# A change to a kernel

A Trainium2 kernel in raw Bass. Each change is traced through the code before it is run; then its result is given, and at the end why.

## The inputs

From the reference program:

~~~python
kernel_name = 'mk_decoder_postln_d1_seqx_r8_15dea4'
~~~

The reference program's inputs, by name, type and shape:

~~~text
x: float32 [32, 56, 128]
ctx_1024: float32 [32, 1500, 128]
L0_attn_Wq: float32 [128, 128]
L0_attn_Wk: float32 [128, 128]
L0_attn_Wv: float32 [128, 128]
L0_attn_Wo: float32 [128, 128]
L0_attn_bo: float32 [128]
L0_attn_proj: float32 [16, 32, 8]
L0_xattn_w_sim: float32 [384]
L0_xattn_b_sim: float32 [1]
L0_xattn_W_qv: float32 [512, 128]
L0_xattn_b_qv: float32 [128]
L0_ffn_Wr1: float32 [128, 64]
L0_ffn_br1: float32 [64]
L0_ffn_ln_scale: float32 [64]
L0_ffn_ln_bias: float32 [64]
L0_ffn_Wr2: float32 [64, 8]
L0_ffn_br2: float32 [8]
L0_ffn_W1: float32 [8, 128, 1024]
L0_ffn_b1: float32 [8, 1024]
L0_ffn_W2: float32 [8, 512, 128]
L0_ffn_b2: float32 [8, 128]
~~~

## The kernel

This version passes the check below. Parts that the changes do not touch are left out, as marked.

~~~python
from contextlib import ExitStack
import concourse.bass as bass
from concourse import mybir
F32 = mybir.dt.float32
BF16 = mybir.dt.bfloat16
I32 = mybir.dt.int32
U32 = mybir.dt.uint32
ALU = mybir.AluOpType
ACT = mybir.ActivationFunctionType
AX = mybir.AxisListType
P = 128
HALF = 64
def tiles(eng, count, ring, body, head=4):
    turns = (count - head - ring) // ring
    for t in range(head):
        body(t, t % ring)
    if turns > 0:
        with eng.Fori(head, head + ring * (turns - 1) + 1, ring) as t0:
            for k in range(ring):
                body(t0 + k, (head + k) % ring)
    for t in range(head + ring * max(turns, 0), count):
        body(t, t % ring)
def before(t, n):
    return isinstance(t, int) and t < n
def build(nc, a, out):
    B, T, D = a["x"].shape
    J = a["ctx_1024"].shape[1]
    H, DK, M = 16, 8, 32
    HM = H * M
    PAIRS = B // 2
    CH = 12
    JP = J // CH
    CG = 4
    NG = CH // CG
    W = CG * JP
    QT = 4
    QW = QT * P
    CR = 4
    E = a["L0_ffn_W1"].shape[0]
    R1 = D // 2
    F = a["L0_ffn_W2"].shape[1]
    FT = F // P
    NT = PAIRS * P
    FULL = B * T // P
    KT = 2 * B * T // P + E - 1
    assert (D, T, J, JP * CH) == (P, 56, 1500, J) and JP <= P and B * T % P == 0
    accd = [nc.dram_tensor(f"accumulated{i}", (NT, D), F32, kind="Internal").ap() for i in range(2)]
    x2d = nc.dram_tensor("x2_rows", (NT, D + E), F32, kind="Internal").ap()
    with ExitStack() as ctx:
        def sb(name, shape, dt=F32):
            return ctx.enter_context(nc.sbuf_tensor(name, shape, dt))
        def sem(name):
            return ctx.enter_context(nc.semaphore(name))
        PS = ctx.enter_context(nc.psum_tensor("PS", [P, 8, 512], F32))
        ident = sb("ident", [P, P])
# ... lines 56 to 114 left out
        cxT = turned[:, :].rearrange("p (u b j) -> p u b j", u=2, b=2)
        mid = sb("mid", [P, J + NG * 4 * P])
        ex = mid[:, 0:J]
        etT = mid[:, J:].rearrange("p (g c i) -> p g c i", g=NG, c=CG)
# ... lines 119 to 121 left out
        m3 = sb("m3", [P, NG])
        nm = sb("nm", [P, 2, 1])
        s3 = sb("s3", [P, 2, NG])
# ... lines 125 to 132 left out
        halves = sb("halves", [P, 2])
# ... lines 134 to 218 left out
        def over_tiles(v):
            return v[:, :].unsqueeze(1).broadcast_to([P, QT, R1])
        NC = 2 * PAIRS // 4
# ... lines 222 to 230 left out
        psC = PS[:, 0:2, 0:W]
        psS = PS[:, 2:5, 0:W]
        psE = PS[:, 5:7, :]
        psO = PS[:, 7, 0:P]
        psX = PS[:, 0:6:5, 0:P]
        def experts(eng, first, count=1):
            return nc.values_load_multi_w_load_instructions(
                eki[0:1, bass.ds(first, count)], engines=[eng.engine], min_val=0, max_val=E - 1,
                skip_runtime_bounds_check_because="they are counted from 0 up and cut off at E - 1 when computed")[1]
        FIRST = [(projT[:, :], a["projT"]), (wqk[:, 0, :], a["L0_attn_Wq"]), (wqk[:, 1, :], a["L0_attn_Wk"])]
        CONSTS = [
# ... lines 242 to 244 left out
        LATE = [
# ... lines 246 to 257 left out
        ATTENTION_CONSTS = 12
        POOL_CONSTS = 22
# ... lines 260 to 265 left out
            def load_x(t, k):
                if not before(t, 2):
                    sp.wait_ge(a_feat, t - 1)
                    sp.wait_ge(a_xb, t - 1)
                sp.dma_start(xT[:, k, :].rearrange("p (b i) -> p b i", b=2)[:, :, 0:T],
                             a["xT"][:, t, :, :]).then_inc(xT_loaded[k], 16)
                for b in range(2):
                    sp.dma_start(xn_in[b * HALF:b * HALF + T, k, :], a["x"][2 * t + b]).then_inc(x_loaded[k], 16)
            def load_ctx(p, k):
                if not before(p, CR):
                    sp.wait_ge(b_pv, p - CR + 1)
                cut = JP // 16 * 16
                for b in range(2):
                    src = a["ctx_1024"][2 * p + b].rearrange("(p c) d -> p c d", c=CH)
                    sp.dma_start(cx[0:cut, k, b], src[0:cut]).then_inc(ctx_loaded[k], 16)
                    sp.dma_start(cx[cut:JP, k, b], src[cut:JP]).then_inc(ctx_loaded[k], 16)
# ... lines 282 to 322 left out
        def _(pool):
# ... lines 324 to 359 left out
            def attention(t, k):
                x = k % 2
                pool.wait_ge(x_loaded[x], 16 * (t - x) + 32)
                if not before(t, 4):
                    pool.wait_ge(a_res, t - 3)
                pool.tensor_tensor(xb[:, k], xn_in[:, x], bo_b[:, :], ALU.add).then_inc(a_xb, 1)
                if not before(t, 1):
                    key_epsilon(t - 1, 1 - x)
            def key_epsilon(t, x):
                pool.wait_ge(a_exp, t + 1)
                pool.tensor_tensor(phi[:, x, HM:2 * HM], phi[:, x, HM:2 * HM], eps6[:, :].broadcast_to([P, HM]),
                                   ALU.add).then_inc(a_phi, 1)
            tiles(pool, PAIRS, 4, attention)
            key_epsilon(PAIRS - 1, 1)
            def products(p):
                pool.wait_ge(b_hqT, p + 1)
                pool.tensor_tensor(x3[:, p], xnT[:, p], hqT[:, p], ALU.mult).then_inc(h_x3, 1)
            def cross(p, k):
                pool.wait_ge(b_xn, p + 1)
                pool.tensor_copy(rows[:, p], xn[:, k % 2]).then_inc(b_rows, 1)
                pool.wait_ge(b_nm, p + 1)
                pool.wait_ge(b_rs, p + 1)
                pool.tensor_tensor(rm_all[:, bass.ds(p, 1)], rs[:, k % 2], nm[:, k % 2], ALU.subtract).then_inc(b_rm, 1)
                if not before(p, 1):
                    products(p - 1)
# ... lines 385 to 415 left out
            def copy_gather_index(k, u):
                if not before(k, 2):
                    pool.wait_ge(gathered[u], 8 * (k - u))
                pool.tensor_copy(gs[:, u], gidx[:, bass.ds(k, 1)]).then_inc(f_gs, 1)
            def copy_scatter_index(k, u):
                if before(k, 1):
                    pool.wait_ge(r_index, 2)
                if not before(k, 2):
                    pool.wait_ge(added[u], 8 * (k - u))
                pool.tensor_copy(ss[:, u], sidx[:, bass.ds(k, 1)]).then_inc(f_ss, 1)
            LAG = 5
            def gather(k, u):
                pool.wait_ge(f_gs, k + 1)
                if not before(k, 2):
                    pool.wait_ge(f_X, k - 1)
                    pool.wait_ge(f_gk, k - 1)
                if not before(k, LAG):
                    copy_scatter_index(k - LAG, (u - LAG) % 2)
                pool.indirect_dma_start(xg[:, u], None, x2d, bass.IndirectOffsetOnAxis(ap=gs[:, u], axis=0),
                                        bounds_check=top_row, oob_is_err=False).then_inc(gathered[u], 16)
            def scatter(k, u, last=False):
                pool.wait_ge(f_ys, k + 1)
                pool.wait_ge(f_ss, k + 1)
                if not last:
                    copy_gather_index(k + LAG + 1, (u + LAG + 1) % 2)
                pool.indirect_dma_start(accd[u], bass.IndirectOffsetOnAxis(ap=ss[:, u], axis=0), ys[:, u], None,
                                        bounds_check=top_row, oob_is_err=False, compute_op=ALU.add).then_inc(added[u], 16)
            def expert_tile(k, u, last=False):
                gather(k, u)
                if before(k, LAG):
                    copy_gather_index(k + 1, 1 - u)
                else:
                    scatter(k - LAG, (u - LAG) % 2, last)
# ... lines 449 to 463 left out
        def _(act):
# ... lines 465 to 468 left out
            def features(t, k):
                act.wait_ge(a_sub, 2 * t + 2)
                act.activation(phi[:, k], phi[:, k], ACT.Exp).then_inc(a_exp, 1)
            def phT_copy(t, k):
                act.wait_ge(a_phT, t + 1)
                if not before(t, 2):
                    act.wait_ge(a_num, t - 1)
                act.activation(phT[:, k], psT, ACT.Identity, bias=eps6[:, :]).then_inc(a_phTs, 1)
            def mT_copy(t, k):
                act.wait_ge(a_mT, t + 1)
                if not before(t, 2):
                    act.wait_ge(a_wo, t - 1)
                act.activation(mgT[:, k], psW[:, 0:P], ACT.Copy).then_inc(a_mTs, 1)
            def attention(t, k):
                if not before(t, 3):
# ... lines 484 to 490 left out
                for b in range(2):
                    rows = slice(b * HALF, (b + 1) * HALF)
                    act.activation(vv[rows, k, :, b, :, 0:DK],
                                   psQ[rows, 2 * P:3 * P].rearrange("p (g h d) -> p g h d", g=4, h=4),
                                   ACT.Copy).then_inc(a_v, 1)
                if not before(t, 1):
                    features(t - 1, 1 - k)
# ... lines 498 to 502 left out
            def ready_table(function):
                act.activation(spare[:, :], eps6[:, :], function)
            def deviations(n, first, end):
                act.wait_ge(ln_ag, n)
                act.activation(rstd[:, first:end], mv[:, first:end, 1], ACT.Sqrt, bias=eps5[:, :]).then_inc(ln_sd, 1)
            def turned_x(p):
                act.wait_ge(b_XT, p + 1)
                act.activation(xnT[:, p], psO, ACT.Copy).then_inc(b_xnT, 1)
            def turned_ctx(p, u, first=0, end=3):
                for g in range(first, end):
                    act.wait_ge(b_T, 6 * p + g + 1)
                    if g == 0 and not before(p, 2):
                        act.wait_ge(b_S, NG * (p - 1))
                    act.activation(cxT[:, u, 0, g * W:(g + 1) * W], psC[:, g % 2], ACT.Copy).then_inc(b_evA, 1)
            def hq_turned(p):
                act.wait_ge(b_HT, p + 1)
                act.activation(hqT[:, p], psO, ACT.Copy).then_inc(b_hqT, 1)
            def cross(p, k, last=False):
                u = k % 2
                if not last:
                    turned_ctx(p + 1, 1 - u, 0, 1)
                if not before(p, 1):
                    hq_turned(p - 1)
                if not last:
                    turned_ctx(p + 1, 1 - u, 1, 3)
                act.wait_ge(b_nm, p + 1)
                if not before(p, 2):
                    act.wait_ge(b_sum, p - 1)
                for g in range(NG):
                    if not before(p, 1):
                        act.wait_ge(b_ET, NG * (p - 1) + g + 1)
                    act.activation(ex[:, g * W:(g + 1) * W], psS[:, g], ACT.Exp, bias=nm[:, u],
                                   accum_out=s3[:, u, g:g + 1]).then_inc(b_exp, 1)
                if not last:
                    turned_x(p + 1)
                act.wait_ge(b_ET, NG * p + 2)
                if not before(p, 1):
                    act.wait_ge(b_pv, p)
                act.activation(etT[0:JP, 1], psE[0:JP, 1].rearrange("p (c i) -> p c i", c=CG),
                               ACT.Copy).then_inc(b_etA, 1)
                act.wait_ge(b_pv, p + 1)
                act.wait_ge(b_rz, p + 1)
                if not before(p, 1):
                    act.wait_ge(b_HT, p)
                act.activation(hq[:, :], psO, ACT.Copy, scale=rz[:, u]).then_inc(b_hq, 1)
            mT_copy(PAIRS - 2, 0)
            act.wait_ge(pool_consts, POOL_CONSTS)
            turned_ctx(0, 0)
            mT_copy(PAIRS - 1, 1)
            deviations(1, 0, PAIRS)
            ready_table(ACT.Exp)
            turned_x(0)
            for p in range(CR):
                cross(p, p)
            with act.Fori(CR, PAIRS - 2 * CR + 1, CR) as p0:
                for k in range(CR):
                    cross(p0 + k, k)
            for p in range(PAIRS - CR, PAIRS):
                cross(p, p % CR, last=(p == PAIRS - 1))
            hq_turned(PAIRS - 1)
            act.wait_ge(h_tr, 1)
            act.activation(rT[:, :, :], PS[0:PAIRS, 6, 0:P].rearrange("p (u i) -> p u i", u=2), ACT.Copy).then_inc(h_cp, 1)
            act.wait_ge(h_sub, 1)
            act.activation(ba[:, :, 0:T], rT[:, :, 0:T], ACT.Exp).then_inc(h_ex, 1)
            def deviations_z(q):
                part = slice(q * QT, (q + 1) * QT)
                act.wait_ge(ln_ag, q + 2)
                act.activation(rstd[:, part], mv[:, part, 1], ACT.Sqrt, bias=eps5[:, :]).then_inc(ln_sd, 1)
            def x2_rows(q):
                act.wait_ge(ln_sh, q + 1)
                for t in range(q * QT, (q + 1) * QT):
                    last = act.activation(x2[:, t], PS[:, 4 + q, t % QT * P:(t % QT + 1) * P], ACT.Identity,
                                          bias=shift[:, t:t + 1], scale=rstd[:, t:t + 1])
                last.then_inc(d_xn, 1)
            def x2_turned(q):
                act.wait_ge(d_T, q + 1)
                if q >= 2:
                    act.wait_ge(d_h, q - 1)
                act.activation(x2s[:, q % 2], PS[:, q, :], ACT.Copy).then_inc(d_cp, 1)
            def squares(q):
                part = slice(q * QT, (q + 1) * QT)
                act.wait_ge(r_hc, q + 1)
                act.activation(rt1[:, part], rt0[:, part], ACT.Square).then_inc(r_sq, 1)
            def deviations_h(q):
                part = slice(q * QT, (q + 1) * QT)
                act.wait_ge(r_vs, q + 1)
                act.activation(rstat[:, 1, part], rstat[:, 1, part], ACT.Sqrt, bias=eps6[:, :],
                               scale=1.0 / R1).then_inc(r_sd, 1)
# ... lines 591 to 616 left out
            for i in range(2):
                act.wait_ge(r_T, i + 1)
                act.activation(hrT[:, i * QT:(i + 1) * QT].rearrange("p q n -> p (q n)"), PS[:, i, :],
                               ACT.Copy).then_inc(r_Tc, 1)
            act.wait_ge(r_dif, 1)
            act.activation(pw[:, 1], pw[:, 0], ACT.Exp).then_inc(r_exp, 1)
            ready_table(ACT.Gelu_apprx_tanh)
            def rows_turned(k, u):
                act.wait_ge(f_X, k + 1)
                if not before(k, 2):
                    act.wait_ge(f_H1, k - 1)
                act.activation(xgT[:, u], psX[:, u], ACT.Copy).then_inc(f_xT, 1)
            def gate_weights(k, u, e):
                if not before(k, 2):
                    act.wait_ge(f_H2, k - 1)
                act.activation(w1t[:, u, F:2 * F], w1s[:, e, F:2 * F], ACT.Copy).then_inc(f_wA, 1)
            def gelus(k, u, e):
                act.wait_ge(f_H2, k + 1)
                if not before(k, 2):
                    act.wait_ge(f_g, k - 1)
                for c in range(FT):
                    last = act.activation(g2[:, u, c * P:(c + 1) * P], PS[:, 2 + 2 * u, c * P:(c + 1) * P],
                                          ACT.Gelu_apprx_tanh, bias=b1c[:, bass.ds(e * 2 * FT + FT + c, 1)])
                last.then_inc(f_ge, 1)
            def expert_tile(k, u, last=False):
                if last:
                    gelus(k, u, *experts(act, k))
                    return
                this, following = experts(act, k, 2)
                rows_turned(k + 1, 1 - u)
                gate_weights(k + 1, 1 - u, following)
                gelus(k, u, this)
# ... lines 649 to 655 left out
            def last_rows(q):
                act.wait_ge(ln_sh, q + 5)
                for t in range(q * QT + QT // 2, (q + 1) * QT):
                    last = act.activation(wide[:, 0, t], x2[:, t], ACT.Identity, bias=shift[:, t:t + 1], scale=rstd[:, t:t + 1])
                last.then_inc(o_y, 1)
# ... lines 661 to 666 left out
        def _(pe):
# ... lines 668 to 690 left out
            def numerators(t, k):
                pe.wait_ge(a_phTs, t + 1)
                pe.wait_ge(a_kvm, t + 1)
                if not before(t, 1):
                    pe.wait_ge(a_mg, t)
                for g in range(4):
                    for b in range(2):
                        last = pe.matmul(psN[b * HALF:(b + 1) * HALF, g * 36:g * 36 + 36],
                                         phT[:, k, g * P + b * HALF:g * P + (b + 1) * HALF],
                                         kvs[:, k, g, b], start=True, stop=True)
                last.then_inc(a_num, 1)
            def turn_merged(t, k):
                pe.wait_ge(a_mg, t + 1)
                if not before(t, 1):
                    pe.wait_ge(a_res, t)
                pe.transpose(psW[:, 0:P], mg[:, k], ident[:, :]).then_inc(a_mT, 1)
            def out_projection(t, k):
                pe.wait_ge(a_mTs, t + 1)
                pe.matmul(psW[:, P:2 * P], mgT[:, k], woT[:, :], start=True, stop=True).then_inc(a_wo, 1)
# ... lines 710 to 729 left out
            def turn_x(p, u):
                pe.wait_ge(b_xn, p + 1)
                if not before(p, 2):
                    pe.wait_ge(b_hqT, p - 1)
                pe.transpose(psO, xn[:, u], ident[:, :]).then_inc(b_XT, 1)
            def turn_ctx(p, k, g):
                if g == 0:
                    pe.wait_ge(ctx_loaded[k], 16 * (p - k) + 64)
                if g >= 2 or not before(p, 1):
                    q, n = (p, g - 2) if g >= 2 else (p - 1, g + 4)
                    pe.wait_ge(b_evA if n < 3 else b_evD, 3 * q + n % 3 + 1)
                for c in range(CG):
                    last = pe.transpose(psC[:, g % 2, c * JP:(c + 1) * JP], cx[0:JP, k, g // 3, (g % 3) * CG + c],
                                        ident[0:JP, 0:JP])
                last.then_inc(b_T, 1)
            def turn_exp(p, g):
                pe.wait_ge(b_exp, NG * p + g + 1)
                if g == 2:
                    pe.wait_ge(b_etD, 2 * p + 1)
                elif not before(p, 1):
                    pe.wait_ge(b_etD, 2 * p) if g == 0 else pe.wait_ge(b_etA, p)
                for c in range(CG):
                    j = g * W + c * JP
                    last = pe.transpose(psE[0:JP, g % 2, c * P:(c + 1) * P], ex[:, j:j + JP], ident[:, :])
                last.then_inc(b_ET, 1)
            def values(p, k, g):
                if g == 1:
                    pe.wait_ge(b_etA, p + 1)
                else:
                    pe.wait_ge(b_etD, 2 * p + 1 + g // 2)
                for c in range(CG):
                    for b in range(2):
                        last = pe.matmul(psO[b * HALF:(b + 1) * HALF], etT[0:JP, g, c, b * HALF:(b + 1) * HALF],
                                         cx[0:JP, k, b, g * CG + c], start=(g == 0 and c == 0),
                                         stop=(g == NG - 1 and c == CG - 1), skip_group_check=True)
                if g == NG - 1:
                    last.then_inc(b_pv, 1)
            def turn_hq(p):
                pe.wait_ge(b_hq, p + 1)
                pe.transpose(psO, hq[:, :], ident[:, :]).then_inc(b_HT, 1)
            def similarities(p, u, g):
                if not before(p, 1):
                    pe.wait_ge(b_exp, NG * (p - 1) + g + 1)
                for b in range(2):
                    last = pe.matmul(psS[b * HALF:(b + 1) * HALF, g], xw[:, u, b * HALF:(b + 1) * HALF],
                                     cxT[:, u, b, g * W:(g + 1) * W], start=True, stop=True)
                last.then_inc(b_S, 1)
            def cross(p, k, last=False):
                u, n = k % 2, (k + 1) % CR
                pe.wait_ge(b_xw, p + 1)
                pe.wait_ge(b_evA, 3 * p + 3)
                pe.wait_ge(b_evD, 3 * p + 3)
                if not last:
                    turn_ctx(p + 1, n, 0)
                similarities(p, u, 0)
                if not before(p, 1):
                    turn_hq(p - 1)
                similarities(p, u, 1)
                if not last:
                    turn_ctx(p + 1, n, 1)
                similarities(p, u, 2)
                if not last:
                    for g in range(2, 5):
                        turn_ctx(p + 1, n, g)
                    turn_x(p + 1, 1 - u)
                turn_exp(p, 0)
                if not last:
                    turn_ctx(p + 1, n, 5)
                turn_exp(p, 1)
                if last:
                    pe.wait_ge(b_hqT, p)
                else:
                    pe.wait_ge(b_xnT, p + 2)
                values(p, k, 0)
                turn_exp(p, 2)
                values(p, k, 1)
                values(p, k, 2)
            tiles(pe, PAIRS, 2, attention)
            out_projection(PAIRS - 3, 1)
            numerators(PAIRS - 2, 0)
            kv_and_turn(PAIRS - 1, 1)
# ... lines 811 to 822 left out
            pe.wait_ge(a_res, PAIRS)
            pe.wait_ge(a_sq, PAIRS)
            turn_x(0, 0)
            for p in range(CR):
                cross(p, p)
            with pe.Fori(CR, PAIRS - 2 * CR + 1, CR) as p0:
                for k in range(CR):
                    cross(p0 + k, k)
            for p in range(PAIRS - CR, PAIRS):
                cross(p, p % CR, last=(p == PAIRS - 1))
            turn_hq(PAIRS - 1)
            pe.wait_ge(b_rm, PAIRS)
            pe.wait_ge(b_etA, PAIRS)
            pe.transpose(PS[0:PAIRS, 6, 0:P], rm_all[:, :], ident[:, :]).then_inc(h_tr, 1)
            def product(q, parts):
                part = slice(q * QT, (q + 1) * QT)
                for i, x in parts:
                    last = pe.matmul(PS[:, q, :], wqv[:, i], x[:, part].rearrange("p t i -> p (t i)"), start=(i == 0),
                                     stop=(i == 3))
                return last
            def heads(q):
                for t in range(q * QT, (q + 1) * QT):
                    last = pe.matmul(PS[:, 4 + q, t % QT * 2:t % QT * 2 + 2], rows[:, t], wcol[:, t], start=True, stop=True)
                last.then_inc(h_head, 1)
            def with_heads(q):
                pe.wait_ge(h_x4, q + 1)
                product(q, [(3, x4)]).then_inc(c_mm, 1)
            def turn_z(q):
                pe.wait_ge(c_z, q + 1)
                for k in range(QT):
                    last = pe.transpose(PS[:, 4 + q, k * P:(k + 1) * P], zT[:, q % 2, k * P:(k + 1) * P], ident[:, :])
                last.then_inc(c_T, 1)
            def turn_x2(q):
                pe.wait_ge(d_xn, q + 1)
                for k in range(QT):
                    last = pe.transpose(PS[:, q, k * P:(k + 1) * P], x2[:, q * QT + k], ident[:, :])
                last.then_inc(d_T, 1)
            def router(q):
                pe.wait_ge(d_cp, q + 1)
                for k in range(QT):
                    last = pe.matmul(PS[:, 4 + q, k * R1:(k + 1) * R1], x2s[:, q % 2, k * P:(k + 1) * P], wr1[:, :],
                                     start=True, stop=True)
                last.then_inc(d_h, 1)
# ... lines 866 to 868 left out
            pe.transpose(PS[:, 6, 0:PAIRS], ba[:, :, :].rearrange("p u i -> p (u i)"),
                         ident[0:PAIRS, 0:PAIRS]).then_inc(h_wT, 1)
            product(1, [(0, xnT)])
            pe.wait_ge(h_wcol, 1)
# ... lines 873 to 923 left out
            def turn_rows(k, u):
                pe.wait_ge(gathered[u], 8 * (k - u) + 16)
                if not before(k, 2):
                    pe.wait_ge(f_xT, k - 1)
                pe.transpose(psX[:, u], xg[:, u, 0:D], ident[:, :]).then_inc(f_X, 1)
            def up(k, u):
                pe.wait_ge(f_xT, k + 1)
# ... lines 931 to 939 left out
            def down(k, u, e):
                pe.wait_ge(f_g, k + 1)
                if not before(k, 2):
                    pe.wait_ge(f_yb, k - 1)
                for f in range(FT):
                    last = pe.matmul(PS[:, 6 + u, 0:P], gg[:, u, f * P:(f + 1) * P], w2s[:, e, f, :],
                                     start=(f == 0), stop=(f == FT - 1))
                last.then_inc(f_Y, 1)
            def expert_tile(k, u, last=False):
                if not last:
                    turn_rows(k + 1, 1 - u)
                up(k, u)
                if not before(k, 1):
                    down(k - 1, 1 - u, *experts(pe, k - 1))
# ... lines 954 to 960 left out
        def _(dve):
            steps = [0]
            def link(ins):
                steps[0] += 1
                ins.then_inc(chain, 1)
                dve.wait_ge(chain, steps[0])
# ... lines 967 to 974 left out
            def keep_kv(t, k):
                dve.wait_ge(a_kv, t + 1)
                if not before(t, 2):
                    dve.wait_ge(a_num, t - 1)
                dve.tensor_tensor(kvs[:, k].rearrange("p g b c -> p (g b c)"), PS[:, 4, 0:2 * H * (DK + 1)],
                                  kvmask[:, :, :, :, :].rearrange("p g b h c -> p (g b h c)"), ALU.mult).then_inc(a_kvm, 1)
            def merged(t, k):
                dve.wait_ge(a_num, t + 1)
                dve.tensor_scalar(den[:, k], num[:, :, DK], M * 1e-6, None, ALU.add).then_inc(a_dn, 1)
                dve.wait_ge(a_dn, t + 1)
                dve.reciprocal(rden[:, k], den[:, k]).then_inc(a_rc, 1)
                dve.wait_ge(a_rc, t + 1)
                if not before(t, 2):
                    dve.wait_ge(a_mT, t - 1)
                dve.tensor_tensor(mg[:, k].rearrange("p (h d) -> p h d", h=H), num[:, :, 0:DK],
                                  rden[:, k].unsqueeze(2).broadcast_to([P, H, DK]), ALU.mult).then_inc(a_mg, 1)
            def residual(t, k):
                dve.wait_ge(a_wo, t + 1)
                dve.wait_ge(a_xb, t + 1)
                dve.tensor_tensor(res[:, t], psW[:, P:2 * P], xb[:, k], ALU.add).then_inc(a_res, 1)
                dve.wait_ge(a_res, t + 1)
                dve.bn_stats(st[:, t], res[:, t]).then_inc(a_st, 1)
            def attention(t, r):
# ... lines 998 to 1001 left out
                if not before(t, 2):
                    dve.wait_ge(a_c, t - 1)
                dve.tensor_reduce(nr[:, k], sq[:, k].rearrange("p (h d) -> p h d", d=DK), AX.X, ALU.add).then_inc(a_nrm, 1)
                for i, ready in enumerate((a_featQ, a_feat)):
                    dve.wait_ge(ready, t + 1)
                    dve.tensor_reduce(mx[:, k, i * H:(i + 1) * H], feat[:, i * H:(i + 1) * H], AX.X,
                                      ALU.max).then_inc(a_max, 1)
                if not before(t, 2):
                    merged(t - 2, k)
# ... lines 1011 to 1021 left out
                if not before(t, 1):
                    keep_kv(t - 1, 1 - k)
            def moments(first, end):
                for t in range(first, end):
                    last = dve.bn_aggr(mv[:, t], st[:, t])
                return last
            def inverse_deviations(n, first, end):
                dve.wait_ge(ln_sd, n)
                link(dve.reciprocal(rstd[:, first:end], rstd[:, first:end]))
            def norm1(p, u):
                if not before(p, 2):
                    dve.wait_ge(b_XT, p - 1)
                    dve.wait_ge(b_rows, p - 1)
                dve.tensor_scalar(xn[:, u], res[:, p], mv[:, p, 0:1], rstd[:, bass.ds(p, 1)], ALU.subtract,
                                  ALU.mult).then_inc(b_xn, 1)
            def row_term(p, u):
                dve.wait_ge(b_xn, p + 1)
                if not before(p, 2):
                    dve.wait_ge(b_rm, p - 1)
                if not before(p, 1):
                    dve.wait_ge(b_rs, p)
                dve.scalar_tensor_tensor(out=tmpr[:, :], in0=xn[:, u], scalar=1.0, in1=w1_b[:, :], op0=ALU.mult,
                                         op1=ALU.mult, accum_out=rs[:, u]).then_inc(b_rs, 1)
            def similarity_weights(p, u):
                dve.wait_ge(b_xnT, p + 1)
                if not before(p, 2):
                    dve.wait_ge(b_S, NG * (p - 1))
                dve.tensor_scalar(xw[:, u], xnT[:, p], wsim[:, 2:3], wsim[:, 1:2], ALU.mult, ALU.add).then_inc(b_xw, 1)
            def turned_ctx(p, u, first=3, end=6):
                for g in range(first, end):
                    dve.wait_ge(b_T, 6 * p + g + 1)
                    dve.tensor_copy(cxT[:, u, 1, (g - 3) * W:(g - 2) * W], psC[:, g % 2]).then_inc(b_evD, 1)
            def cross(p, k, last=False):
                u = k % 2
                for g in range(NG):
                    dve.wait_ge(b_S, NG * p + g + 1)
                    if g == 0 and not before(p, 1):
                        dve.wait_ge(b_nm, p)
                    dve.tensor_reduce(m3[:, g:g + 1], psS[:, g], AX.X, ALU.max).then_inc(b_mx, 1)
                    if g == 0 and not last:
                        norm1(p + 1, 1 - u)
                    if g == 1 and not last:
                        row_term(p + 1, 1 - u)
                dve.wait_ge(b_mx, NG * p + NG)
                if not before(p, 2):
                    dve.wait_ge(b_rm, p - 1)
                    dve.wait_ge(b_exp, NG * (p - 1))
                dve.tensor_reduce(nm[:, u], m3[:, :], AX.X, ALU.max, negate=True).then_inc(b_nm, 1)
                if not last:
                    turned_ctx(p + 1, 1 - u, 3, 5)
                dve.wait_ge(b_ET, NG * p + 1)
                if not before(p, 1):
                    dve.wait_ge(b_pv, p)
                dve.tensor_copy(etT[0:JP, 0], psE[0:JP, 0].rearrange("p (c i) -> p c i", c=CG)).then_inc(b_etD, 1)
                if not last:
                    turned_ctx(p + 1, 1 - u, 5, 6)
                    similarity_weights(p + 1, 1 - u)
                dve.wait_ge(b_exp, NG * p + NG)
                if not before(p, 1):
                    dve.wait_ge(b_rz, p)
                dve.tensor_reduce(s1[:, :], s3[:, u], AX.X, ALU.add).then_inc(b_sum, 1)
                dve.wait_ge(b_ET, NG * p + NG)
                dve.tensor_copy(etT[0:JP, 2], psE[0:JP, 0].rearrange("p (c i) -> p c i", c=CG)).then_inc(b_etD, 1)
                dve.wait_ge(b_sum, p + 1)
                if not before(p, 2):
                    dve.wait_ge(b_hq, p - 1)
                dve.reciprocal(rz[:, u], s1[:, :]).then_inc(b_rz, 1)
            tiles(dve, PAIRS, 4, attention)
            residual(PAIRS - 3, 1)
            merged(PAIRS - 2, 0)
            keep_kv(PAIRS - 1, 1)
            dve.wait_ge(a_st, PAIRS - 2)
            moments(0, PAIRS - 2)
            residual(PAIRS - 2, 2)
            merged(PAIRS - 1, 1)
            turned_ctx(0, 0, 3, 5)
            residual(PAIRS - 1, 3)
            dve.wait_ge(a_st, PAIRS)
            moments(PAIRS - 2, PAIRS).then_inc(ln_ag, 1)
            inverse_deviations(1, 0, PAIRS)
            norm1(0, 0)
            turned_ctx(0, 0, 5, 6)
            dve.wait_ge(late_loaded, 16 * len(LATE))
            row_term(0, 0)
            similarity_weights(0, 0)
            for p in range(CR):
                cross(p, p)
            with dve.Fori(CR, PAIRS - 2 * CR + 1, CR) as p0:
                for k in range(CR):
                    cross(p0 + k, k)
            for p in range(PAIRS - CR, PAIRS):
                cross(p, p % CR, last=(p == PAIRS - 1))
            link(dve.tensor_reduce(halves[:, :], ident[:, :].rearrange("p (b i) -> p b i", b=2), AX.X, ALU.add))
            dve.wait_ge(h_cp, 1)
            rows = rT[:, :, 0:T]
            link(dve.tensor_scalar(rows, rows, bsim[:, :], None, ALU.add))
# ... lines 1118 to 1125 left out
            dve.tensor_tensor(wcol[:, :, :], PS[:, 6, 0:PAIRS].unsqueeze(2).broadcast_to([P, PAIRS, 2]),
                              halves[:, :].unsqueeze(1).broadcast_to([P, PAIRS, 2]), ALU.mult).then_inc(h_wcol, 1)
            def keep_heads(q):
                dve.wait_ge(h_head, q + 1)
                dve.tensor_copy(hcb[:, 2 * q * QT:2 * (q + 1) * QT], PS[:, 4 + q, 0:2 * QT]).then_inc(h_hcb, 1)
            def z_sum(q):
                dve.wait_ge(c_mm, q + 1)
                if q >= 2:
                    dve.wait_ge(c_T, q - 1)
                dve.scalar_tensor_tensor(out=zT[:, q % 2], in0=PS[:, q, :], scalar=bqv[:, :],
                                         in1=xnT[:, q * QT:(q + 1) * QT].rearrange("p t i -> p (t i)"),
                                         op0=ALU.add, op1=ALU.add).then_inc(c_z, 1)
            def z_stats(q):
                dve.wait_ge(c_T, q + 1)
                for t in range(q * QT, (q + 1) * QT):
                    last = dve.bn_stats(st[:, t], PS[:, 4 + q, t % QT * P:(t % QT + 1) * P])
                link(last)
                moments(q * QT, (q + 1) * QT).then_inc(ln_ag, 1)
            def norm2(q):
                part = slice(q * QT, (q + 1) * QT)
                inverse_deviations(q + 2, q * QT, (q + 1) * QT)
                dve.scalar_tensor_tensor(out=shift[:, part], in0=mv[:, part, 0], scalar=-1.0, in1=rstd[:, part],
                                         op0=ALU.mult, op1=ALU.mult).then_inc(ln_sh, 1)
            def over_units(v):
                return v.unsqueeze(2).broadcast_to([P, QT, R1])
            def centred(q):
                part = slice(q * QT, (q + 1) * QT)
                dve.wait_ge(d_h, q + 1)
                raw = rt2[:, part]
                link(dve.tensor_tensor(raw, PS[:, 4 + q, 0:QT * R1].rearrange("p (t n) -> p t n", n=R1),
                                       over_tiles(br1_b), ALU.add))
                link(dve.tensor_reduce(rstat[:, 0, part], raw, AX.X, ALU.add))
                link(dve.tensor_scalar(rstat[:, 0, part], rstat[:, 0, part], -1.0 / R1, None, ALU.mult))
                dve.tensor_tensor(rt0[:, part], raw, over_units(rstat[:, 0, part]), ALU.add).then_inc(r_hc, 1)
            def variance(q):
                part = slice(q * QT, (q + 1) * QT)
                dve.wait_ge(r_sq, q + 1)
                dve.tensor_reduce(rstat[:, 1, part], rt1[:, part], AX.X, ALU.add).then_inc(r_vs, 1)
            def normed(q):
                part = slice(q * QT, (q + 1) * QT)
                dve.wait_ge(r_sd, q + 1)
                link(dve.reciprocal(rstat[:, 2, part], rstat[:, 1, part]))
                dve.tensor_tensor(rt0[:, part], rt0[:, part], over_units(rstat[:, 2, part]), ALU.mult).then_inc(r_nrm, 1)
# ... lines 1169 to 1207 left out
            def logits(i):
                part = slice(i * PAIRS // 2, (i + 1) * PAIRS // 2)
                dve.wait_ge(r_lg, i + 1)
                link(dve.tensor_tensor(lg[:, part], PS[:, 6 + i, i * P // 2:(i + 1) * P // 2].rearrange("p (t e) -> p t e", e=E),
                                       br2_b[:, :].unsqueeze(1).broadcast_to([P, PAIRS // 2, E]), ALU.add))
                for t in range(i * PAIRS // 2, (i + 1) * PAIRS // 2):
                    last = dve.max(top[:, t], lg[:, t])
                link(last)
            def places(i):
                for t in range(i * PAIRS // 2, (i + 1) * PAIRS // 2):
                    last = dve.max_index(topi[:, t], top[:, t], lg[:, t])
                return last
# ... lines 1220 to 1273 left out
            link(dve.tensor_tensor(tokk[:, :], tokk[:, :], table[:, 1], ALU.add))
            dve.tensor_scalar(gidx[:, :], tokk[:, :], 0.0, None, ALU.max).then_inc(r_index, 1)
            link(dve.tensor_scalar(tmpk[:, :], table[:, 0], 0.0, float(2 * NT), ALU.is_equal, ALU.mult))
            dve.tensor_tensor(sidx[:, :], tokk[:, :], tmpk[:, :], ALU.add).then_inc(r_index, 1)
            def weights(k, u, e):
                if not before(k, 2):
                    dve.wait_ge(f_H1, k - 1)
                dve.tensor_copy(w1t[:, u, 0:F], w1s[:, e, 0:F]).then_inc(f_wD, 1)
# ... lines 1282 to 1292 left out
            def result(k, u, e):
                dve.wait_ge(f_Y, k + 1)
                if not before(k, 2):
                    dve.wait_ge(f_ys, k - 1)
                dve.tensor_tensor(yb[:, u], PS[:, 6 + u, 0:P], b2b[:, e, :], ALU.add).then_inc(f_yb, 1)
                dve.wait_ge(f_yb, k + 1)
                if not before(k, 2):
                    dve.wait_ge(added[u], 8 * (k - u))
                dve.tensor_scalar(ys[:, u], yb[:, u], gk[:, bass.ds(k * E + e, 1)], None, ALU.mult).then_inc(f_ys, 1)
            def keep_gates(k, u):
                dve.wait_ge(gathered[u], 8 * (k - u) + 16)
                dve.tensor_copy(gk[:, bass.ds(k * E, E)], xg[:, u, D:]).then_inc(f_gk, 1)
            def expert_tile(k, u, last=False):
                back = 0 if before(k, 2) else 2
                e = experts(dve, k - back, back + (1 if last else 2))
                if not last:
                    weights(k + 1, 1 - u, e[-1])
                    keep_gates(k + 1, 1 - u)
                if not before(k, 2):
                    result(k - 2, u, e[0])
                gated(k, u, e[-1] if last else e[-2])
# ... lines 1314 to 1323 left out
            def last_stats(q):
                dve.wait_ge(o_sum, q + 1)
                for t in range(q * QT, (q + 1) * QT):
                    last = dve.bn_stats(st[:, t], x2[:, t])
                link(last)
                moments(q * QT, (q + 1) * QT).then_inc(ln_ag, 1)
# ... lines 1330 to 1343 left out
def kernel(**inputs):
# ... lines 1345 to 1348 left out
    B, T, D = given["x"].shape
# ... lines 1350 to 1361 left out
    for n, v in given.items():
        v = np.ascontiguousarray(v)
        arrays["in_" + n] = v
        aps[n] = nc.dram_tensor("in_" + n, v.shape, mybir.dt.from_np(v.dtype), kind="ExternalInput").ap()
    out = nc.dram_tensor("out_0", (B, T, D), mybir.dt.float32, kind="ExternalOutput").ap()
# ... lines 1367 to 1369 left out
~~~

## The check

Each version is built for the chip and then run in the instruction-level simulator with its race detector on. The run must end, and the outputs must be finite and agree with the reference within bounds. A version can fail by a data race, a semaphore race, a deadlock, NaN or inf, wrong values, a read of memory that it has not written, or a refusal by the build. The simulator fills memory that was never written with NaN and refuses most reads of bytes that still belong to an earlier tile. The race detector takes semaphore waits and drains, with what follows from them, as order. Queue order serves between TensorE's matmuls and transposes, except in the row-tile case below; on another engine it does not order a compute instruction's write after an earlier compute instruction's read, whatever the distance. It also counts as data races, when nothing orders them, two engines on one PSUM bank and 32-partition quadrant, reads included; two matmuls from different row tiles of one tiling mode into one bank and quadrant; and two Pool instructions in which different Q7 cores both read or both write the same 16 partitions, the cores being counted from each operand's start partition. A wait on an engine's compute instruction covers its earlier compute instructions. Most reads of SBUF or PSUM bytes last written under another tensor's name are refused, padding included.

## Change 1, to the kernel above

~~~diff
--- before.py
+++ after.py
@@ -22,6 +22,8 @@
         body(t, t % ring)
 def before(t, n):
     return isinstance(t, int) and t < n
+def after(t, n, count):
+    return isinstance(t, int) and t + n >= count
 def build(nc, a, out):
     B, T, D = a["x"].shape
     J = a["ctx_1024"].shape[1]
@@ -508,38 +510,43 @@
             def turned_x(p):
                 act.wait_ge(b_XT, p + 1)
                 act.activation(xnT[:, p], psO, ACT.Copy).then_inc(b_xnT, 1)
-            def turned_ctx(p, u, first=0, end=3):
-                for g in range(first, end):
-                    act.wait_ge(b_T, 6 * p + g + 1)
-                    if g == 0 and not before(p, 2):
-                        act.wait_ge(b_S, NG * (p - 1))
-                    act.activation(cxT[:, u, 0, g * W:(g + 1) * W], psC[:, g % 2], ACT.Copy).then_inc(b_evA, 1)
+            def turned_ctx(p, u, g):
+                act.wait_ge(b_T, 6 * p + g + 1)
+                if g == 0 and not before(p, 2):
+                    act.wait_ge(b_S, NG * (p - 1))
+                act.activation(cxT[:, u, g // 3, g % 3 * W:(g % 3 + 1) * W], psC[:, 0], ACT.Copy).then_inc(b_evA, 1)
             def hq_turned(p):
                 act.wait_ge(b_HT, p + 1)
                 act.activation(hqT[:, p], psO, ACT.Copy).then_inc(b_hqT, 1)
-            def cross(p, k, last=False):
+            def exponentials(p, u, g):
+                if g == 0:
+                    act.wait_ge(b_nm, p + 1)
+                    if not before(p, 2):
+                        act.wait_ge(b_sum, p - 1)
+                if not before(p, 1):
+                    act.wait_ge(b_ET, NG * (p - 1) + g + 1)
+                act.activation(ex[:, g * W:(g + 1) * W], psS[:, g], ACT.Exp, bias=nm[:, u],
+                               accum_out=s3[:, u, g:g + 1]).then_inc(b_exp, 1)
+            def cross(p, k):
                 u = k % 2
-                if not last:
-                    turned_ctx(p + 1, 1 - u, 0, 1)
                 if not before(p, 1):
                     hq_turned(p - 1)
-                if not last:
-                    turned_ctx(p + 1, 1 - u, 1, 3)
-                act.wait_ge(b_nm, p + 1)
-                if not before(p, 2):
-                    act.wait_ge(b_sum, p - 1)
-                for g in range(NG):
-                    if not before(p, 1):
-                        act.wait_ge(b_ET, NG * (p - 1) + g + 1)
-                    act.activation(ex[:, g * W:(g + 1) * W], psS[:, g], ACT.Exp, bias=nm[:, u],
-                                   accum_out=s3[:, u, g:g + 1]).then_inc(b_exp, 1)
-                if not last:
+                exponentials(p, u, 1)
+                if not after(p, 1, PAIRS):
                     turned_x(p + 1)
+                if not after(p, 2, PAIRS):
+                    turned_ctx(p + 2, u, 0)
+                exponentials(p, u, 2)
                 act.wait_ge(b_ET, NG * p + 2)
                 if not before(p, 1):
                     act.wait_ge(b_pv, p)
                 act.activation(etT[0:JP, 1], psE[0:JP, 1].rearrange("p (c i) -> p c i", c=CG),
                                ACT.Copy).then_inc(b_etA, 1)
+                if not after(p, 2, PAIRS):
+                    turned_ctx(p + 2, u, 2)
+                    turned_ctx(p + 2, u, 4)
+                if not after(p, 1, PAIRS):
+                    exponentials(p + 1, 1 - u, 0)
                 act.wait_ge(b_pv, p + 1)
                 act.wait_ge(b_rz, p + 1)
                 if not before(p, 1):
@@ -547,18 +554,23 @@
                 act.activation(hq[:, :], psO, ACT.Copy, scale=rz[:, u]).then_inc(b_hq, 1)
             mT_copy(PAIRS - 2, 0)
             act.wait_ge(pool_consts, POOL_CONSTS)
-            turned_ctx(0, 0)
+            turned_ctx(0, 0, 0)
+            turned_ctx(0, 0, 2)
             mT_copy(PAIRS - 1, 1)
+            turned_ctx(0, 0, 4)
             deviations(1, 0, PAIRS)
             ready_table(ACT.Exp)
             turned_x(0)
+            for g in range(0, 6, 2):
+                turned_ctx(1, 1, g)
+            exponentials(0, 0, 0)
             for p in range(CR):
                 cross(p, p)
             with act.Fori(CR, PAIRS - 2 * CR + 1, CR) as p0:
                 for k in range(CR):
                     cross(p0 + k, k)
             for p in range(PAIRS - CR, PAIRS):
-                cross(p, p % CR, last=(p == PAIRS - 1))
+                cross(p, p % CR)
             hq_turned(PAIRS - 1)
             act.wait_ge(h_tr, 1)
             act.activation(rT[:, :, :], PS[0:PAIRS, 6, 0:P].rearrange("p (u i) -> p u i", u=2), ACT.Copy).then_inc(h_cp, 1)
@@ -731,13 +743,14 @@
                 pe.wait_ge(b_xn, p + 1)
                 if not before(p, 2):
                     pe.wait_ge(b_hqT, p - 1)
+                elif p == 1:
+                    pe.wait_ge(b_xnT, 1)
                 pe.transpose(psO, xn[:, u], ident[:, :]).then_inc(b_XT, 1)
             def turn_ctx(p, k, g):
                 if g == 0:
                     pe.wait_ge(ctx_loaded[k], 16 * (p - k) + 64)
                 if g >= 2 or not before(p, 1):
-                    q, n = (p, g - 2) if g >= 2 else (p - 1, g + 4)
-                    pe.wait_ge(b_evA if n < 3 else b_evD, 3 * q + n % 3 + 1)
+                    pe.wait_ge(b_evD if g % 2 else b_evA, 3 * p + g // 2)
                 for c in range(CG):
                     last = pe.transpose(psC[:, g % 2, c * JP:(c + 1) * JP], cx[0:JP, k, g // 3, (g % 3) * CG + c],
                                         ident[0:JP, 0:JP])
@@ -768,42 +781,46 @@
                 pe.wait_ge(b_hq, p + 1)
                 pe.transpose(psO, hq[:, :], ident[:, :]).then_inc(b_HT, 1)
             def similarities(p, u, g):
+                if g == 0:
+                    pe.wait_ge(b_xw, p + 1)
+                    pe.wait_ge(b_evA, 3 * p + 3)
+                    pe.wait_ge(b_evD, 3 * p + 3)
                 if not before(p, 1):
                     pe.wait_ge(b_exp, NG * (p - 1) + g + 1)
                 for b in range(2):
                     last = pe.matmul(psS[b * HALF:(b + 1) * HALF, g], xw[:, u, b * HALF:(b + 1) * HALF],
                                      cxT[:, u, b, g * W:(g + 1) * W], start=True, stop=True)
                 last.then_inc(b_S, 1)
-            def cross(p, k, last=False):
-                u, n = k % 2, (k + 1) % CR
-                pe.wait_ge(b_xw, p + 1)
-                pe.wait_ge(b_evA, 3 * p + 3)
-                pe.wait_ge(b_evD, 3 * p + 3)
-                if not last:
-                    turn_ctx(p + 1, n, 0)
-                similarities(p, u, 0)
-                if not before(p, 1):
-                    turn_hq(p - 1)
-                similarities(p, u, 1)
-                if not last:
-                    turn_ctx(p + 1, n, 1)
-                similarities(p, u, 2)
-                if not last:
-                    for g in range(2, 5):
-                        turn_ctx(p + 1, n, g)
+            def cross(p, k):
+                u = k % 2
+                def next_ctx(g):
+                    if not after(p, 2, PAIRS):
+                        turn_ctx(p + 2, (k + 2) % CR, g)
+                def next_similarities(g):
+                    if not after(p, 1, PAIRS):
+                        similarities(p + 1, 1 - u, g)
+                turn_exp(p, 0)
+                if not after(p, 1, PAIRS):
                     turn_x(p + 1, 1 - u)
-                turn_exp(p, 0)
-                if not last:
-                    turn_ctx(p + 1, n, 5)
+                next_ctx(0)
                 turn_exp(p, 1)
-                if last:
+                if after(p, 1, PAIRS):
                     pe.wait_ge(b_hqT, p)
                 else:
                     pe.wait_ge(b_xnT, p + 2)
                 values(p, k, 0)
+                next_ctx(1)
+                next_similarities(0)
                 turn_exp(p, 2)
+                next_ctx(2)
+                next_similarities(1)
                 values(p, k, 1)
+                next_ctx(3)
+                next_similarities(2)
+                next_ctx(4)
                 values(p, k, 2)
+                next_ctx(5)
+                turn_hq(p)
             tiles(pe, PAIRS, 2, attention)
             out_projection(PAIRS - 3, 1)
             numerators(PAIRS - 2, 0)
@@ -823,14 +840,18 @@
             pe.wait_ge(a_res, PAIRS)
             pe.wait_ge(a_sq, PAIRS)
             turn_x(0, 0)
+            for g in range(NG):
+                turn_ctx(1, 1, g)
+                similarities(0, 0, g)
+            for g in range(NG, 6):
+                turn_ctx(1, 1, g)
             for p in range(CR):
                 cross(p, p)
             with pe.Fori(CR, PAIRS - 2 * CR + 1, CR) as p0:
                 for k in range(CR):
                     cross(p0 + k, k)
             for p in range(PAIRS - CR, PAIRS):
-                cross(p, p % CR, last=(p == PAIRS - 1))
-            turn_hq(PAIRS - 1)
+                cross(p, p % CR)
             pe.wait_ge(b_rm, PAIRS)
             pe.wait_ge(b_etA, PAIRS)
             pe.transpose(PS[0:PAIRS, 6, 0:P], rm_all[:, :], ident[:, :]).then_inc(h_tr, 1)
@@ -1047,45 +1068,56 @@
                 if not before(p, 2):
                     dve.wait_ge(b_S, NG * (p - 1))
                 dve.tensor_scalar(xw[:, u], xnT[:, p], wsim[:, 2:3], wsim[:, 1:2], ALU.mult, ALU.add).then_inc(b_xw, 1)
-            def turned_ctx(p, u, first=3, end=6):
-                for g in range(first, end):
-                    dve.wait_ge(b_T, 6 * p + g + 1)
-                    dve.tensor_copy(cxT[:, u, 1, (g - 3) * W:(g - 2) * W], psC[:, g % 2]).then_inc(b_evD, 1)
-            def cross(p, k, last=False):
-                u = k % 2
-                for g in range(NG):
-                    dve.wait_ge(b_S, NG * p + g + 1)
-                    if g == 0 and not before(p, 1):
-                        dve.wait_ge(b_nm, p)
-                    dve.tensor_reduce(m3[:, g:g + 1], psS[:, g], AX.X, ALU.max).then_inc(b_mx, 1)
-                    if g == 0 and not last:
-                        norm1(p + 1, 1 - u)
-                    if g == 1 and not last:
-                        row_term(p + 1, 1 - u)
+            def turned_ctx(p, u, g):
+                dve.wait_ge(b_T, 6 * p + g + 1)
+                if g == 1 and not before(p, 2):
+                    dve.wait_ge(b_S, NG * (p - 1))
+                dve.tensor_copy(cxT[:, u, g // 3, g % 3 * W:(g % 3 + 1) * W], psC[:, 1]).then_inc(b_evD, 1)
+            def maxima(p, g):
+                dve.wait_ge(b_S, NG * p + g + 1)
+                if g == 0 and not before(p, 1):
+                    dve.wait_ge(b_nm, p)
+                dve.tensor_reduce(m3[:, g:g + 1], psS[:, g], AX.X, ALU.max).then_inc(b_mx, 1)
+            def row_maxima(p, u):
                 dve.wait_ge(b_mx, NG * p + NG)
                 if not before(p, 2):
                     dve.wait_ge(b_rm, p - 1)
                     dve.wait_ge(b_exp, NG * (p - 1))
                 dve.tensor_reduce(nm[:, u], m3[:, :], AX.X, ALU.max, negate=True).then_inc(b_nm, 1)
-                if not last:
-                    turned_ctx(p + 1, 1 - u, 3, 5)
-                dve.wait_ge(b_ET, NG * p + 1)
-                if not before(p, 1):
+            def turned_exp(p, g):
+                dve.wait_ge(b_ET, NG * p + g + 1)
+                if g == 0 and not before(p, 1):
                     dve.wait_ge(b_pv, p)
-                dve.tensor_copy(etT[0:JP, 0], psE[0:JP, 0].rearrange("p (c i) -> p c i", c=CG)).then_inc(b_etD, 1)
-                if not last:
-                    turned_ctx(p + 1, 1 - u, 5, 6)
+                dve.tensor_copy(etT[0:JP, g], psE[0:JP, 0].rearrange("p (c i) -> p c i", c=CG)).then_inc(b_etD, 1)
+            def cross(p, k):
+                u = k % 2
+                turned_exp(p, 0)
+                if not after(p, 1, PAIRS):
                     similarity_weights(p + 1, 1 - u)
+                if not after(p, 2, PAIRS):
+                    norm1(p + 2, u)
+                    row_term(p + 2, u)
+                    turned_ctx(p + 2, u, 1)
+                if not after(p, 1, PAIRS):
+                    maxima(p + 1, 0)
                 dve.wait_ge(b_exp, NG * p + NG)
                 if not before(p, 1):
                     dve.wait_ge(b_rz, p)
                 dve.tensor_reduce(s1[:, :], s3[:, u], AX.X, ALU.add).then_inc(b_sum, 1)
-                dve.wait_ge(b_ET, NG * p + NG)
-                dve.tensor_copy(etT[0:JP, 2], psE[0:JP, 0].rearrange("p (c i) -> p c i", c=CG)).then_inc(b_etD, 1)
+                turned_exp(p, 2)
                 dve.wait_ge(b_sum, p + 1)
                 if not before(p, 2):
                     dve.wait_ge(b_hq, p - 1)
                 dve.reciprocal(rz[:, u], s1[:, :]).then_inc(b_rz, 1)
+                if not after(p, 1, PAIRS):
+                    maxima(p + 1, 1)
+                if not after(p, 2, PAIRS):
+                    turned_ctx(p + 2, u, 3)
+                if not after(p, 1, PAIRS):
+                    maxima(p + 1, 2)
+                    row_maxima(p + 1, 1 - u)
+                if not after(p, 2, PAIRS):
+                    turned_ctx(p + 2, u, 5)
             tiles(dve, PAIRS, 4, attention)
             residual(PAIRS - 3, 1)
             merged(PAIRS - 2, 0)
@@ -1093,25 +1125,34 @@
             dve.wait_ge(a_st, PAIRS - 2)
             moments(0, PAIRS - 2)
             residual(PAIRS - 2, 2)
+            turned_ctx(0, 0, 1)
             merged(PAIRS - 1, 1)
-            turned_ctx(0, 0, 3, 5)
+            turned_ctx(0, 0, 3)
             residual(PAIRS - 1, 3)
             dve.wait_ge(a_st, PAIRS)
             moments(PAIRS - 2, PAIRS).then_inc(ln_ag, 1)
             inverse_deviations(1, 0, PAIRS)
             norm1(0, 0)
-            turned_ctx(0, 0, 5, 6)
+            turned_ctx(0, 0, 5)
             dve.wait_ge(late_loaded, 16 * len(LATE))
+            similarity_weights(0, 0)
             row_term(0, 0)
-            similarity_weights(0, 0)
+            maxima(0, 0)
+            turned_ctx(1, 1, 1)
+            maxima(0, 1)
+            norm1(1, 1)
+            row_term(1, 1)
+            maxima(0, 2)
+            row_maxima(0, 0)
+            turned_ctx(1, 1, 3)
+            turned_ctx(1, 1, 5)
             for p in range(CR):
                 cross(p, p)
             with dve.Fori(CR, PAIRS - 2 * CR + 1, CR) as p0:
                 for k in range(CR):
                     cross(p0 + k, k)
             for p in range(PAIRS - CR, PAIRS):
-                cross(p, p % CR, last=(p == PAIRS - 1))
-            link(dve.tensor_reduce(halves[:, :], ident[:, :].rearrange("p (b i) -> p b i", b=2), AX.X, ALU.add))
+                cross(p, p % CR)
             dve.wait_ge(h_cp, 1)
             rows = rT[:, :, 0:T]
             link(dve.tensor_scalar(rows, rows, bsim[:, :], None, ALU.add))
~~~

### Trace

1. The diff, hunk by hunk:
 - `after(t, n, count)`: new Python helper.
 - ACT: `turned_ctx(p, u, g)` reads only psC bank 0 (even g) and increments `b_evA`. `exponentials` is split out. `cross(p)` works on context p+2 and on exponential (p+1, 0). The prologue turns pair 1.
 - PE: `turn_x` gets a `b_xnT` wait for p == 1. `turn_ctx` waits on `b_evA` or `b_evD` by parity. `similarities` takes over the three waits of `cross`. `cross` is reordered and ends with `turn_hq(p)`. The prologue adds context 1 and similarities 0.
 - DVE: `turned_ctx` reads only bank 1 (odd g). `maxima`, `row_maxima` and `turned_exp` are split out. `cross` is software-pipelined, with a new prologue. The line `link(dve.tensor_reduce(halves[:, :], ident...` is removed.

2. psC counts. Even g goes to ACT and odd g to DVE, three each per pair. `turn_ctx` waits for `3 * p + g // 2`. At p=1, g=0 that is `b_evA` 3 (pair 0's g=0,2,4), and g=1 needs `b_evD` 3. At g=2 it is `b_evA` 4, which is (1,0) read out. At p=2, g=5 it is `b_evD` 8, pair 2's g=1 and g=3. Each wait names the last reader of the bank to be written. Bank 0 has only ACT as reader and bank 1 only DVE, so no two engines share a bank unordered.

3. Is cxT overwritten early? Pair p+2 uses slot u, last read by `similarities(p)`. ACT at g=0 waits `b_S >= NG * (p + 1)`, and DVE at g=1 now has the same wait. At p=0 that is 3, all of pair 0's similarities. Later g follow in each queue behind that wait. `similarities(p+1, .., 0)` waits `b_evA` and `b_evD` at 3p+6, covering both halves. Closed.

4. psS. `similarities(p+1, g)` waits `b_exp >= 3p + g + 1`, so exponential (p, g) has read the bank. That exponential follows `b_nm >= p + 1`, and so all maxima of p. The order of exponentials is (0,0),(0,1),(0,2),(1,0), so `b_exp` still counts by 3p+g+1. Banks 2 to 4 are ordered.

5. psO, bank 7. In PE `cross(p)`: `turn_x(p+1)` waits `b_hqT >= p` (for turn_x(1), `b_xnT` 1); `values(p)` waits `b_xnT >= p + 2`; `turn_hq(p)` waits `b_hq >= p + 1`, which ACT gives after reading psO. The last pair waits `b_hqT >= PAIRS - 1` before values. Each overwrite follows the previous read.

6. psE and etT. turn_exp(p,0) waits `b_etD` 2p, (p,1) waits `b_etA` p, and (p,2) waits `b_etD` 2p+1. DVE increments `b_etD` in that order, 2p+1 then 2p+2. etT slots are rewritten behind `b_pv >= p`. ex is rewritten behind `b_ET >= 3(p-1)+g+1`. All agree.

7. Small DVE buffers.
 - xn slot u: norm1(p+2) needs `b_XT` and `b_rows` at p+1. The DVE's own read by row_term(p) is covered because row_term(p+1) waited `b_rs >= p + 1`.
 - rs: `b_rm >= p + 1`, which Pool reaches from nm(p), produced in DVE cross(p-1).
 - m3: maxima(p+1,0) waits `b_nm >= p + 1`.
 - nm: row_maxima(p+1) waits `b_rm >= p` and `b_exp >= 3p`.
 - s3: exponential (p+1,0) waits `b_sum >= p`.
 - xw: `b_S >= 3p` before weights (p+1).
 Queue order is not relied upon here; semaphore waits are.

8. Does the loop deadlock? Take p=0. exp(0,0), turn_exp(0,0), turn_x(1), then ACT exp(0,1) and turned_x(1). DVE turned_exp(0,0) and weights(1). PE values(0,0), turn_ctx(2,1) with `b_evD` 6 from the prologue, similarities(1,0). DVE maxima(1,0) then passes. ACT exp(0,2) lets PE reach turn_exp(0,2), and DVE turned_exp(0,2) and the reciprocal follow. PE turn_ctx(2,3) needs `b_evD` 7, given before maxima(1,0). similarities(1,2) lets row_maxima(1) finish, so ACT exp(1,0) passes. hq and turn_hq(0) close the trip. A middle p gives the same with shifts. At the last p, every p+1 or p+2 item is dropped on all three engines by the same `after` tests.

9. Ring of cx: pair p+2 is read during cross(p). `load_ctx(p+2)` needs `b_pv >= p - 1`, already reached. `ctx_loaded` waits `16 * (p - k) + 64`, with 64 per load and trips of four: correct.

10. Prologue. DVE now waits for `b_T` 2 before `merged(PAIRS - 1, 1)`. It depends on where PE issues turn_ctx(0, 0, 1) relative to turn_merged(PAIRS - 1), which is in the left-out PE lines. This stays open. The pair 1 part is in order: turn_ctx(1,1,3) needs `b_evD` 4, given after maxima(0,0), which needs only similarities(0,0).

11. The removed reduce. Before the change, the DVE wrote halves from the two 64-column halves of ident:
 `link(dve.tensor_reduce(halves[:, :], ident[:, :].rearrange("p (b i) -> p b i", b=2), AX.X, ALU.add))`.
 Does another line write it now? No added line in any hunk names halves. The hunk offsets add up to 2, 7, 12, 13, 17, 21 and 32, matching the headers. Among printed lines, only its allocation `halves = sb("halves", [P, 2])` and one reader remain.

12. The reader is unchanged: `dve.tensor_tensor(wcol[:, :, :], PS[:, 6, 0:PAIRS]..., halves[:, :].unsqueeze(1).broadcast_to([P, PAIRS, 2]), ALU.mult)`. It takes all 128 partitions by 2 floats of halves, which nothing printed has written. The simulator holds NaN there. PE then waits `h_wcol` and uses wcol in `heads(q)` as the moving operand. An unseen second writer is possible only if the old reduce was redundant, and nothing printed suggests that.

13. Did the removed link carry order as well? `steps[0]` counts in Python, so the later chain values shift together. The next DVE instruction waits `h_cp`. Only the data is lost.

14. Weighing. The pipelined loop closes in counts and slots; the prologue placement is a possible but unsupported deadlock. The missing write of halves is certain on every schedule from the printed lines. The forecast is a read of never-written SBUF at the wcol product. It might instead be reported as the NaN it delivers.

Verdict before the run: it reads memory that it has not written, or goes out of bounds (chance of passing: 5 in 100).

### Result

The version read memory that it had not written, or went out of bounds.

~~~text
RuntimeError: Attempt to read data for sbuf tensor halves (id: 78) accessed memory that's uninitialized
~~~

## Trying a fix

Steps 11 and 12 found this fault: the message names `sbuf tensor halves`, id 78, as uninitialized. The change's last hunk removed its only printed writer. Restoring that line before `dve.wait_ge(h_cp, 1)` supplies the data, and its `link` orders it before the `wcol` product.

~~~diff
--- before.py
+++ after.py
@@ -1154,4 +1154,5 @@
             for p in range(PAIRS - CR, PAIRS):
                 cross(p, p % CR)
+            link(dve.tensor_reduce(halves[:, :], ident[:, :].rearrange("p (b i) -> p b i", b=2), AX.X, ALU.add))
             dve.wait_ge(h_cp, 1)
             rows = rT[:, :, 0:T]
~~~

The reduce writes all 128 by 2 values of `halves`, and `link` waits for it before the later product. Its chain count rises with the increment, and it touches no PSUM and no reused buffer. The failed run had already reached a read behind the pipelined pairs, so a deadlock in the prologue or the loop is unlikely. A race or wrong value that the first error hid remains the smaller risk. Chance of passing: 92 in 100.

The patched version passed the check.

The patched version passed, so the restored reduce gives `halves` its data and nothing else in the check was hidden behind the refused read; it was not run on a chip. The patch cures the fault and adds no more order than the original line had. It gives up only the removal of that line, and the pipelined loops and prologues stay. No hunk was run alone, so the pass does not prove each by itself.

## Why change 1 failed

The deciding rule, that a version fails by reading memory it has not written, comes from the check. Before the change, the reduce ran ahead of the `wcol` product, and `link` made the DVE wait for it. The Trainium skill's Vector engine page reports stale reads when one DVE instruction reads what the one before it wrote with no semaphore between, and names the semaphore as one remedy.

A chip would be harmed too (not run). By the code, the PSUM values would be multiplied by whatever SBUF held in `halves` to make `wcol`, and `heads(q)` takes `wcol` as its moving operand, so the head values would be arbitrary.

The trace in hindsight. The forecast was right, and steps 11 and 12 decided it; both hold. The recounted values hold: `b_evD` 8 for pair 2 at g=5, `b_evD` 6 and 7 for pair 2 at g=1 and g=3, `b_S` 3 for pair 2's first overwrite, and hunk offsets 2, 7, 12, 13, 17, 21 and 32. Step 10 rested on left-out PE lines and stayed open; the patched version keeps that prologue and ends, so there is no deadlock there in the simulator. The possible second writer of step 12 is ruled out by the message. Step 14's alternative, a reported NaN, did not occur: the read itself was refused.

To carry over. When a loop is restructured and the code around its last call is replaced, list every removed line that is not part of the loop, and for each buffer it wrote find another writer before the first remaining read.
